# PSUM bank placement of the shared-expert up-projection tiles in the fused LSTM and mixture-of-experts kernel

A Trainium2 kernel in raw Bass, reviewed for correctness before it was run.

## The reference

~~~python
import numpy as np
import jax
import jax.numpy as jnp
def _softmax(x, axis=-1):
    return jax.nn.softmax(x, axis=axis)
def _gelu(x):
    return jax.nn.gelu(x, approximate=True)
def _silu(x):
    return jax.nn.silu(x)
def _sigmoid(x):
    return jax.nn.sigmoid(x)
def _layernorm(x, axis=-1, eps=1e-05):
    m = jnp.mean(x, axis=axis, keepdims=True)
    v = jnp.var(x, axis=axis, keepdims=True)
    return (x - m) / jnp.sqrt(v + eps)
def _scatter_add(tgt, idx, src, axis=0):
    return tgt.at[idx].add(src)
def _segment_sum(src, seg, n):
    return jax.ops.segment_sum(src, seg, n)
kernel_name = 'mk_cond_resid_d2_seqx_r4_da0455'
def setup_inputs(seed: int=0):
    np.random.seed(seed)
    _w = jnp.asarray
    def _rec_inputs():
        import jax
        import jax.numpy as jnp
        _rk = jax.random.key(seed)
        x = -0.000125 + 0.9999 * jax.random.normal(jax.random.fold_in(_rk, 1), (2, 1024, 256), jnp.float32)
        _lenS = 1024 - jax.random.randint(jax.random.fold_in(_rk, 7), (2,), 0, max(1, 1024 // 4) + 1, jnp.int32)
        _lenS2 = 1024 - jax.random.randint(jax.random.fold_in(_rk, 8), (2,), 0, max(1, 1024 // 4) + 1, jnp.int32)
        cond_1024 = -0.00493535 + 1.00056 * jax.random.normal(jax.random.fold_in(_rk, 11), (2, 256), jnp.float32)
        return (x, cond_1024)
    x, cond_1024 = _rec_inputs()
    def _L0_cond_setup():
        import jax, jax.numpy as jnp
        import numpy as np
        import math
        N, T, D, H = (64, 128, 256, 256)
        key = jax.random.key(seed)
        k1, k2, k3, k4 = jax.random.split(key, 4)
        x = jax.random.normal(k1, (N, T, D), dtype=jnp.float32)
        h0 = jax.random.normal(k2, (N, H), dtype=jnp.float32)
        Wx = jax.random.normal(k3, (D, 4 * H), dtype=jnp.float32) / math.sqrt(D)
        Wh = jax.random.normal(k4, (H, 4 * H), dtype=jnp.float32) / math.sqrt(H)
        b = jnp.zeros((4 * H,), dtype=jnp.float32)
        return {'x': x, 'h0': h0, 'Wx': Wx, 'Wh': Wh, 'b': b}
    _L0_cond_all = _L0_cond_setup()
    _L0_cond_in = {k: v for k, v in _L0_cond_all.items() if k in ('Wx', 'Wh', 'b')}
    del _L0_cond_all
    def _L1_cond_setup():
        import jax, jax.numpy as jnp
        import numpy as np
        D_MODEL = 256
        D_FF = 1024
        N_EXPERTS = 8
        TOP_K = 2
        N_SHARED = 2
        B, T = (4, 512)
        key = jax.random.key(seed)
        ks = jax.random.split(key, 9)
        Hs = D_FF // 2
        Hr = D_FF // 4
        inp = {'x': jax.random.normal(ks[0], (B, T, D_MODEL), dtype=jnp.float32), 't_emb': jax.random.normal(ks[1], (B, D_MODEL), dtype=jnp.float32), 'W_router': 0.01 * jax.random.normal(ks[2], (N_EXPERTS, 2 * D_MODEL), dtype=jnp.float32), 'router_bias': jnp.zeros((N_EXPERTS,), dtype=jnp.float32), 's_w1': 0.02 * jax.random.normal(ks[3], (N_SHARED, Hs, D_MODEL), dtype=jnp.float32), 's_w3': 0.02 * jax.random.normal(ks[4], (N_SHARED, Hs, D_MODEL), dtype=jnp.float32), 's_w2': 0.02 * jax.random.normal(ks[5], (N_SHARED, D_MODEL, Hs), dtype=jnp.float32), 'r_w1': 0.02 * jax.random.normal(ks[6], (N_EXPERTS, Hr, D_MODEL), dtype=jnp.float32), 'r_w2': 0.02 * jax.random.normal(ks[7], (N_EXPERTS, D_MODEL, Hr), dtype=jnp.float32)}
        return inp
    _L1_cond_all = _L1_cond_setup()
    _L1_cond_in = {k: v for k, v in _L1_cond_all.items() if k in ('W_router', 'router_bias', 's_w1', 's_w3', 's_w2', 'r_w1', 'r_w2')}
    del _L1_cond_all
    return {'x': x, 'cond_1024': cond_1024, 'L0_cond_Wx': _L0_cond_in['Wx'], 'L0_cond_Wh': _L0_cond_in['Wh'], 'L0_cond_b': _L0_cond_in['b'], 'L1_cond_W_router': _L1_cond_in['W_router'], 'L1_cond_router_bias': _L1_cond_in['router_bias'], 'L1_cond_s_w1': _L1_cond_in['s_w1'], 'L1_cond_s_w3': _L1_cond_in['s_w3'], 'L1_cond_s_w2': _L1_cond_in['s_w2'], 'L1_cond_r_w1': _L1_cond_in['r_w1'], 'L1_cond_r_w2': _L1_cond_in['r_w2']}
def reference(x, cond_1024, L0_cond_Wx, L0_cond_Wh, L0_cond_b, L1_cond_W_router, L1_cond_router_bias, L1_cond_s_w1, L1_cond_s_w3, L1_cond_s_w2, L1_cond_r_w1, L1_cond_r_w2):
    import jax
    import jax.numpy as jnp
    def _L0_cond_ref(x, h0, Wx, Wh, b):
        import jax, jax.numpy as jnp
        import numpy as np
        import math
        N, T, D, H = (64, 128, 256, 256)
        Hdim = h0.shape[1]
        c0 = jnp.zeros_like(h0)
        xW = jnp.einsum('ntd,dk->tnk', x, Wx) + b
        def step(carry, xw_t):
            prev_h, prev_c = carry
            a = xw_t + prev_h @ Wh
            i = jax.nn.sigmoid(a[:, :Hdim])
            f = jax.nn.sigmoid(a[:, Hdim:2 * Hdim])
            o = jax.nn.sigmoid(a[:, 2 * Hdim:3 * Hdim])
            g = jnp.tanh(a[:, 3 * Hdim:])
            next_c = f * prev_c + i * g
            next_h = o * jnp.tanh(next_c)
            return ((next_h, next_c), next_h)
        _, hs = jax.lax.scan(step, (h0, c0), xW)
        return jnp.transpose(hs, (1, 0, 2))
    def _L1_cond_ref(x, t_emb, W_router, router_bias, s_w1, s_w3, s_w2, r_w1, r_w2):
        import jax, jax.numpy as jnp
        import numpy as np
        D_MODEL = 256
        D_FF = 1024
        N_EXPERTS = 8
        TOP_K = 2
        N_SHARED = 2
        B, T = (4, 512)
        Bn, Tn, C = x.shape
        N = Bn * Tn
        x_flat = x.reshape(N, C)
        t_flat = jnp.broadcast_to(t_emb[:, None, :], (Bn, Tn, C)).reshape(N, C)
        shared_out = jnp.zeros_like(x_flat)
        for e in range(N_SHARED):
            h = jax.nn.silu(x_flat @ s_w1[e].T) * (x_flat @ s_w3[e].T)
            shared_out = shared_out + h @ s_w2[e].T
        shared_out = shared_out / N_SHARED
        router_in = jnp.concatenate([x_flat, t_flat], axis=-1)
        s = jax.nn.sigmoid((router_in @ W_router.T).astype(jnp.float32))
        sel_scores = s + router_bias
        _, topk_idx = jax.lax.top_k(sel_scores, TOP_K)
        s_sel = jnp.take_along_axis(s, topk_idx, axis=1)
        denom = jnp.sum(s_sel, axis=1, keepdims=True)
        gates = jnp.where(denom > 1e-09, s_sel / (denom + 1e-09), 1.0 / TOP_K).astype(x.dtype)
        gates_full = jnp.sum(jax.nn.one_hot(topk_idx, N_EXPERTS, dtype=x.dtype) * gates[..., None], axis=1)
        routed_out = jnp.zeros_like(x_flat)
        for e in range(N_EXPERTS):
            h = jax.nn.gelu(x_flat @ r_w1[e].T, approximate=False)
            routed_out = routed_out + h @ r_w2[e].T * gates_full[:, e:e + 1]
        out = (shared_out + routed_out) / (N_SHARED + TOP_K)
        return out.reshape(Bn, Tn, C)
    x = x + _L0_cond_ref(x, cond_1024, L0_cond_Wx, L0_cond_Wh, L0_cond_b)
    x = x + _L1_cond_ref(x, cond_1024, L1_cond_W_router, L1_cond_router_bias, L1_cond_s_w1, L1_cond_s_w3, L1_cond_s_w2, L1_cond_r_w1, L1_cond_r_w2)
    return x
_drawn_inputs = setup_inputs
def setup_inputs(seed=0):
    import zlib
    import numpy as np
    out = dict(_drawn_inputs(seed))
    spreads = {'L0_cond_b': (0.0, 0.1), 'L1_cond_router_bias': (0.0, 0.737)}
    factors = {'cond_1024': 8.0,
     'L1_cond_W_router': 8.0,
     'L1_cond_s_w1': 8.0,
     'L1_cond_s_w3': 8.0,
     'L1_cond_s_w2': 8.0,
     'L1_cond_r_w1': 5.933,
     'L1_cond_r_w2': 5.759}
    for name, (base, spread) in spreads.items():
        noise = np.random.default_rng([zlib.crc32(name.encode()), seed]).standard_normal(out[name].shape)
        drawn = base * np.exp(spread * noise) if base else spread * noise
        out[name] = jnp.asarray(drawn.astype(out[name].dtype))
    for name, factor in factors.items():
        out[name] = (out[name] * factor).astype(out[name].dtype)
    return out
~~~

## The kernel before

This version failed with a data race:

~~~text
PsumBankConflict: PSUM bank conflict (core 0): PE WRITE(up_sh) and the earlier Activation READ(up_sh) both use PSUM bank 4, partitions 0-31, and nothing orders them: the earlier instruction is Activation instruction #13 and engine PE is only synchronized with Activation instructions through #12. Two engines may not access one 2048-byte PSUM bank within the same 32-partition quadrant at the same time, reads included and whether or not their bytes overlap (here partitions 0-127 on Activation and 0-127 on PE): the bank is one single-ported RAM per partition and the hardware does not arbitrate. On trn2 the NEFF runs to completion and NRT reports TRAINIUM_NC_ERROR_TYPE_PSUM_COLLISION (NRT_EXEC_COMPLETED_WITH_ERR, code 1004), a colliding read can return corrupted data and a colliding Activation or DVE write is mostly dropped; measured for every pairing of a PE write, an Activation read or write and a DVE read or write in one block, clean across quadrants and across banks. Order the two with a semaphore wait, or put them on different banks. (neuron-cc's scheduler fences such pairs, in a pass concourse does not run; Tile serializes the accesses to each PSUM bank.)
Prior Instruction I-278 : ACT Activation wait:S[up_for_scalar]>=1 out=[dt.float32@th_set:[[128, 128], [1, 128]]] in=[dt.float32@up_sh_set:[[512, 128], [1, 128]], 0, 0.5, 0] func=ActivationFunctionType.Tanh  update:S[activated]++1
[cut]
~~~

~~~python
from contextlib import ExitStack
import numpy as np
import concourse.bass as bass
from concourse import mybir
ALU = mybir.AluOpType
ACT = mybir.ActivationFunctionType
F32 = mybir.dt.float32
F16 = mybir.dt.float16
U32 = mybir.dt.uint32
AX = mybir.AxisListType
RMAX = bass.bass_isa.ReduceOp.max
P = 128
B, T, D = 2, 1024, 256
KC = D // P
H4 = 4 * D
MC = H4 // P
HC = KC * B
GATES = MC * B
GI, FG, OG = 4 * B, 2 * B, 2 * B
PARTS = 3
NTOK = B * T
BANK = 512
TS = 64
TT = TS * B
NT = T // TS
HS = 8
PIECES = TS // HS
NE = 8
FSH = 1024
NQ = FSH // P
HR = 256
RC = HR // P
S0 = 2.0 ** 20
F_OF, GI_OF, O_OF, C_OF = 1, 2, 3, 4
LOGITS = 1
LT = 3
UP1 = {3 * q + 2: q for q in range(NQ)}
UP3 = {3 * q + 3: q for q in range(NQ)}
DOWN_SH = {3 * q + 4: q for q in range(NQ)}
R0 = 3 * NQ + 2
UP_R0 = {R0 + 4 * e: e for e in range(NE)}
UP_R1 = {R0 + 4 * e + 1: e for e in range(NE)}
GATE0 = {R0 + 4 * e + 2: e for e in range(NE)}
GATE1 = {R0 + 4 * e + 3: e for e in range(NE)}
DOWN_R0 = {R0 + 4 * e + 6: e for e in range(NE)}
DOWN_R1 = {R0 + 4 * e + 7: e for e in range(NE)}
LAST = R0 + 4 * NE + 3
def cond_resid_kernel(nc, xT, condT, wx, wh, bT, wr, rb, sw1, sw3, sw2, rw1, rw2, eye, iota, outT):
    with ExitStack() as ctx:
        def sb(name, shape, dt=F32):
            return ctx.enter_context(nc.sbuf_tensor(name, shape, dt))
        def sem(name):
            return ctx.enter_context(nc.semaphore(name))
        def bank(name, n=1):
            return ctx.enter_context(nc.psum_tensor(name, [P, n * BANK], F32))
        gates = bank("gates", 3)
        state, up_sh, up_rt, acc_lg, xw_gb = (bank(n) for n in ("state", "up_sh", "up_rt", "acc_lg", "xw_gb"))
        gi_ps = gates[:, BANK - PARTS * GI:BANK]
        f_ps = gates[:, BANK:BANK + PARTS * FG]
        o_ps = gates[:, 2 * BANK:2 * BANK + PARTS * OG]
        gif_xw = gates[:, BANK - PARTS * GI:BANK + PARTS * FG].rearrange("p (m j b) -> p m j b", j=PARTS, b=B)[:, :, 2, :]
        o_xw = o_ps.rearrange("p (m j b) -> p m j b", j=PARTS, b=B)[:, :, 2, :]
        gi_sum = gates[:, 0:GI]
        f_sum = gates[:, 2 * BANK - FG:2 * BANK]
        o_sum = gates[:, 3 * BANK - OG:3 * BANK]
        cs = state[:, 0:HC * 3].rearrange("p (c j) -> p c j", j=3)
        a1, a3 = up_sh[:, 0:TT], up_sh[:, TT:2 * TT]
        acc = acc_lg[:, 0:KC * TT]
        logits = acc_lg[:, KC * TT:KC * TT + NE]
        xw_ps, gb_ps = xw_gb[:, 0:TT], xw_gb[:, TT:2 * TT]
        x_sb = sb("x_sb", [P, KC, NTOK + TT])
        xw = sb("xw", [P, (T + TS) * GATES])
        cond_sb = sb("cond_sb", [P, HC])
        wx_sb = sb("wx_sb", [P, KC, H4])
        wh_sb = sb("wh_sb", [P, KC, H4])
        wh_hi = sb("wh_hi", [P, KC, H4], F16)
        wh_lo = sb("wh_lo", [P, KC, H4], F16)
        b_sb = sb("b_sb", [P, MC])
        b_scaled = sb("b_scaled", [P, MC])
        wr_sb = sb("wr_sb", [P, 2 * KC, NE])
        rb_sb = sb("rb_sb", [P, NE])
        sw1_sb = sb("sw1_sb", [P, KC, FSH])
        sw3_sb = sb("sw3_sb", [P, KC, FSH])
        sw2_sb = sb("sw2_sb", [P, NQ, D])
        rw1_sb = sb("rw1_sb", [P, KC, NE * HR])
        rw2_sb = sb("rw2_sb", [P, NE * RC, D])
        eye_sb = sb("eye_sb", [P, P])
        iota_sb = sb("iota_sb", [P, NE])
        wmax = sb("wmax", [P, 1])
        wtop = sb("wtop", [P, 1])
        sc = sb("sc", [P, 8])
        half_p, inv_p, w_scale = sc[:, 0:1], sc[:, 1:2], sc[:, 2:3]
        half_p4 = sb("half_p4", [P, OG])
        hw0 = sb("hw0", [P, GATES])
        hh = sb("hh", [P, KC, 2, B], F16)
        h32 = sb("h32", [P, 2, HS, HC])
        seeds = sb("seeds", [P, 2, HS, GATES])
        fac_add = sb("fac_add", [P, 2, HC, 3])
        fac, addend = fac_add[:, 0, :, :], fac_add[:, 1, :, :]
        gi_out = fac_add[:].rearrange("p a c j -> p (a c j)")[:, 2:2 + 2 * (HC * 3 - 1)].rearrange(
            "p (a z) -> p a z", a=2)[:, :, 0:HC * 3 - 2:3]
        tf = sb("tf", [P, FG])
        tc = sb("tc", [P, HC])
        c_now = sb("c_now", [P, HC])
        to = sb("to", [P, OG])
        to1 = sb("to1", [P, OG])
        cexp = sb("cexp", [P, KC, TT])
        h_part = sb("h_part", [P, KC, HS * B])
        x_new = sb("x_new", [P, KC, TT])
        xt = sb("xt", [P, KC, TT])
        rt = sb("rt", [P, 10, NE])
        m8 = sb("m8", [P, 8])
        i8 = sb("i8", [P, 8], U32)
        if8 = sb("if8", [P, 8])
        den = sb("den", [P, 6])
        gfull = sb("gfull", [P, NE])
        th = sb("th", [P, TT])
        uu = sb("uu", [P, TT])
        hid_sh = sb("hid_sh", [P, TT])
        ge = sb("ge", [P, RC, TT])
        hid_rt = sb("hid_rt", [P, 2, RC, TT])
        osb = sb("osb", [P, KC, TT])
        s_lw, s_xw0, s_in, s_mw = sem("wh_loaded"), sem("first_x_loaded"), sem("all_x_loaded"), sem("moe_weights_loaded")
        s_link, s_own = sem("vector_setup_step"), sem("vector_step_done")
        s_setup = sem("vector_setup_done")
        s_top = sem("max_over_partitions")
        s_xwp0, s_xwc0 = sem("first_xw_product"), sem("first_xw_copied")
        s_hhi, s_hlo = sem("h_hi_ready"), sem("h_lo_ready")
        s_mul, s_sum, s_tanh = sem("f_gi_o_multiplied"), sem("f_gi_o_c_summed"), sem("f_gi_o_c_tanh")
        s_piece, s_staged, s_added = sem("piece_of_steps_done"), sem("piece_staged"), sem("h_added_to_x")
        s_xt = sem("tile_copied")
        s_xwp, s_xwe = sem("xw_product"), sem("xw_copied")
        s_lg, s_lc, s_lt = sem("logits"), sem("logits_clamped"), sem("logits_tanh")
        s_chain = sem("vector_router_step")
        s_gate = sem("gates_ready")
        s_up, s_up3, s_act = sem("up_for_scalar"), sem("up_w3_done"), sem("activated")
        s_u, s_hs, s_hr = sem("silu_product"), sem("shared_hidden_ready"), sem("routed_hidden_ready")
        s_dn = sem("mixture_summed")
        s_fin, s_st, s_free = sem("tile_finished"), sem("tile_stored"), sem("output_buffer_free")
        def take_back(eng, s, n):
            eng.wait_ge(s, n)
            eng.sem_inc(s, -n)
        block = ctx.enter_context(nc.Block())
        @block.sync
        def _(sp):
            for dst, src in ((wh_sb[:], wh), (cond_sb[:], condT)):
                sp.dma_start(dst, src).then_inc(s_lw, 16)
            for dst, src in ((x_sb[:, :, 0:TT], xT[:, :, 0:TT]), (wx_sb[:], wx), (b_sb[:], bT)):
                sp.dma_start(dst, src).then_inc(s_xw0, 16)
            for dst, src in ((wr_sb[:], wr), (rb_sb[:], rb), (iota_sb[:], iota), (eye_sb[:], eye),
                             (x_sb[:, :, TT:NTOK], xT[:, :, TT:NTOK])):
                sp.dma_start(dst, src).then_inc(s_in, 16)
            for dst, src in ((sw1_sb, sw1), (sw3_sb, sw3), (sw2_sb, sw2), (rw1_sb, rw1), (rw2_sb, rw2)):
                sp.dma_start(dst[:], src).then_inc(s_mw, 16)
            with sp.Fori(0, NT + 1) as n:
                sp.sem_inc(s_free, 1)
                take_back(sp, s_fin, KC)
                sp.dma_start(outT[:, :, bass.ds(n * TT, TT)], osb[:]).then_inc(s_st, 16)
                take_back(sp, s_st, 16)
        @block.gpsimd
        def _(pool):
            g = nc.gpsimd
            g.memset(x_sb[:, :, NTOK:NTOK + TT], 0.0).then_inc(s_added, 1)
            g.memset(xt[:], 0.0).then_inc(s_xt, 1)
            pool.wait_ge(s_setup, 1)
            g.partition_all_reduce(wtop[:], wmax[:], P, RMAX).then_inc(s_top, 1)
            pool.wait_ge(s_xwc0, MC + 1)
            g.tensor_copy(seeds[:].rearrange("p a s g -> p (a s g)"), xw[:, GATES:(2 * HS + 1) * GATES]).then_inc(s_staged, 2)
            take_back(pool, s_added, 1)
            with pool.Fori(0, NT) as it:
                for q in range(PIECES):
                    pool.wait_ge(s_piece, q + 1)
                    g.tensor_tensor(h_part[:].rearrange("p k (s b) -> p k s b", b=B),
                                    h32[:, q % 2, :, :].rearrange("p s (k b) -> p k s b", b=B),
                                    inv_p.rearrange("p (k s b) -> p k s b", k=1, s=1).broadcast_to([P, KC, HS, B]),
                                    ALU.mult).then_inc(s_added, 1)
                    pool.wait_ge(s_added, 2 * q + 1)
                    g.tensor_tensor(x_new[:, :, q * HS * B:(q + 1) * HS * B], h_part[:],
                                    x_sb[:, :, bass.ds(it * TT + q * HS * B, HS * B)], ALU.add).then_inc(s_added, 1)
                    g.tensor_copy(seeds[:, q % 2, :, :].rearrange("p s g -> p (s g)"),
                                  xw[:, bass.ds(it * (TS * GATES) + ((q + 2) * HS + 1) * GATES, HS * GATES)]).then_inc(s_staged, 1)
                pool.wait_ge(s_added, 2 * PIECES)
                g.tensor_copy(xt[:], x_new[:]).then_inc(s_xt, 1)
                take_back(pool, s_piece, PIECES)
                take_back(pool, s_added, 2 * PIECES)
        @block.scalar
        def _(act):
            activation = nc.scalar.activation
            nc.scalar.preload_act_table(ACT.Gelu)
            def mixture(s, xw_at=None):
                if s == LT:
                    act.wait_ge(s_lc, 1)
                    activation(rt[:, 1, :], rt[:, 0, :], ACT.Tanh, scale=-1.0 / 64).then_inc(s_lt, 1)
                if s in UP1:
                    act.wait_ge(s_up, UP1[s] + 1)
                    activation(th[:], a1, ACT.Tanh, scale=0.5).then_inc(s_act, 1)
                if s in UP3 and xw_at is not None:
                    m = UP3[s]
                    act.wait_ge(s_xwp, m + 1)
                    activation(xw_at[:, :, m * B:(m + 1) * B], xw_ps.rearrange("p (t b) -> p t b", b=B), ACT.Identity,
                               bias=b_scaled[:, m:m + 1], scale=S0 * (2.0 if m < KC else 1.0)).then_inc(s_xwe, 1)
                if s in UP_R1:
                    act.wait_ge(s_up, NQ + UP_R1[s] + 1)
                    activation(ge[:], up_rt[:, 0:RC * TT].rearrange("p (c t) -> p c t", c=RC), ACT.Gelu).then_inc(s_act, 1)
            with act.Fori(0, NT) as it:
                xw_at = xw[:, bass.ds((it + 1) * (TS * GATES), TS * GATES)].rearrange("p (t g) -> p t g", g=GATES)
                for s in range(TS):
                    act.wait_ge(s_sum, 4 * s + F_OF)
                    activation(tf[:], f_sum, ACT.Tanh, scale=0.5 / S0).then_inc(s_tanh, 1)
                    act.wait_ge(s_sum, 4 * s + GI_OF)
                    activation(gi_out, gi_sum.rearrange("p (g c) -> p g c", g=2), ACT.Tanh, scale=0.5 / S0).then_inc(s_tanh, 1)
                    act.wait_ge(s_sum, 4 * s + O_OF)
                    activation(to[:], o_sum, ACT.Tanh, scale=0.5 / S0).then_inc(s_tanh, 1)
                    act.wait_ge(s_sum, 4 * s + C_OF)
                    activation(tc[:], cs[:, :, 2], ACT.Tanh, scale=0.5).then_inc(s_tanh, 1)
                    mixture(s, xw_at)
                take_back(act, s_sum, 4 * TS)
                take_back(act, s_up, NQ + NE)
                take_back(act, s_xwp, NQ)
                take_back(act, s_lc, 1)
            for s in range(LAST + 1):
                mixture(s)
        @block.vector
        def _(dve):
            v = nc.vector
            done = [0]
            def link(ins):
                done[0] += 1
                ins.then_inc(s_link, 1)
                dve.wait_ge(s_link, done[0])
            dve.wait_ge(s_lw, 32)
            v.tensor_reduce(wmax[:], wh_sb[:], AX.XY, ALU.max, apply_absolute_value=True).then_inc(s_setup, 1)
            dve.wait_ge(s_top, 1)
            link(v.tensor_scalar(sc[:, 3:4], wtop[:], 2.0 ** -40, None, ALU.max))
            link(v.tensor_scalar(sc[:, 4:5].bitcast(U32), sc[:, 3:4].bitcast(U32), 0x7F800000, None, ALU.bitwise_and))
            link(v.reciprocal(sc[:, 5:6], sc[:, 4:5]))
            link(v.tensor_scalar(sc[:, 6:7], sc[:, 5:6], 2.0 ** 13, S0, ALU.mult, ALU.min))
            link(v.tensor_scalar(w_scale, sc[:, 6:7], S0 / 2.0 ** 15, None, ALU.max))
            link(v.tensor_scalar(inv_p, w_scale, 1.0 / S0, None, ALU.mult))
            link(v.reciprocal(sc[:, 7:8], inv_p))
            link(v.tensor_scalar(half_p, sc[:, 7:8], 0.5, None, ALU.mult))
            link(v.tensor_copy(half_p4[:], half_p.broadcast_to([P, OG])))
            for lo, hi, more in ((0, D, 2.0), (D, H4, 1.0)):
                scaled = xw[:, 0:KC * (hi - lo)].rearrange("p (k n) -> p k n", k=KC)
                link(v.tensor_scalar(wh_hi[:, :, lo:hi], wh_sb[:, :, lo:hi], w_scale, more, ALU.mult, ALU.mult))
                link(v.tensor_scalar(scaled, wh_sb[:, :, lo:hi], w_scale, more, ALU.mult, ALU.mult))
                link(v.tensor_tensor(wh_lo[:, :, lo:hi], scaled, wh_hi[:, :, lo:hi], ALU.subtract))
            dve.wait_ge(s_xw0, 48)
            for m in range(MC):
                dve.wait_ge(s_xwp0, m + 1)
                v.tensor_scalar(xw[:, 0:TS * GATES].rearrange("p (t g) -> p t g", g=GATES)[:, :, m * B:(m + 1) * B],
                                (up_sh, up_rt)[m % 2][:, 0:TT].rearrange("p (t b) -> p t b", b=B),
                                b_sb[:, m:m + 1], S0 * (2.0 if m < KC else 1.0), ALU.add, ALU.mult).then_inc(s_xwc0, 1)
            link(v.tensor_scalar(b_scaled[:, 0:KC], b_sb[:, 0:KC], 2.0 * S0, None, ALU.mult))
            link(v.tensor_scalar(b_scaled[:, KC:MC], b_sb[:, KC:MC], S0, None, ALU.mult))
            dve.wait_ge(s_xwp0, MC + 1)
            dve.wait_ge(s_xwc0, MC)
            link(v.tensor_scalar(hw0[:], acc_lg[:, 0:GATES], S0, None, ALU.mult))
            link(v.tensor_scalar(hw0[:, 0:HC], hw0[:, 0:HC], 2.0, None, ALU.mult))
            v.tensor_tensor(xw[:, 0:GATES], xw[:, 0:GATES], hw0[:], ALU.add).then_inc(s_xwc0, 1)
            dve.wait_ge(s_xwc0, MC + 1)
            v.tensor_copy(gif_xw, xw[:, 0:GI + FG].rearrange("p (m b) -> p m b", b=B))
            v.tensor_copy(o_xw, xw[:, GI + FG:GATES].rearrange("p (m b) -> p m b", b=B))
            link(v.memset(fac_add[:], 1.0))
            link(v.memset(fac[:, :, 0], 0.0))
            link(v.memset(c_now[:], 0.0))
            link(v.tensor_copy(cexp[:].rearrange("p k (t b) -> p k t b", b=B),
                               cond_sb[:].rearrange("p (k o b) -> p k o b", k=KC, o=1).broadcast_to([P, KC, TS, B])))
            link(v.memset(x_new[:], 0.0))
            v.memset(hh[:], 0.0).then_inc(s_hhi, 1)
            v.memset(hw0[:], 0.0).then_inc(s_hlo, 1)
            lg, nl, e, num, dn, sg, mask, t0, t1, t2 = (rt[:, j, :] for j in range(10))
            total, guarded, inverse, weight, share, half = (den[:, j:j + 1] for j in range(6))
            def mixture(s, ch):
                def chain(ins):
                    ch[0] += 1
                    ins.then_inc(s_chain, 1)
                def chained():
                    dve.wait_ge(s_chain, ch[0])
                if s == LOGITS:
                    dve.wait_ge(s_lg, 1)
                    v.tensor_scalar(lg, logits, 80.0, -80.0, ALU.min, ALU.max).then_inc(s_lc, 1)
                if s == 4:
                    dve.wait_ge(s_lt, 1)
                    chain(v.tensor_scalar(num, nl, 1.0, None, ALU.add))
                    chain(v.tensor_scalar(dn, nl, -1.0, 1.0, ALU.mult, ALU.add))
                    chained()
                    chain(v.reciprocal(t0, dn))
                if s == 5:
                    chained()
                    chain(v.tensor_tensor(e, num, t0, ALU.mult))
                    chained()
                    chain(v.tensor_tensor(t0, e, e, ALU.mult))
                if s in (7, 8):
                    chained()
                    chain(v.tensor_tensor(e, t0, t0, ALU.mult))
                    chained()
                    chain(v.tensor_tensor(t0, e, e, ALU.mult))
                if s == 10:
                    chained()
                    chain(v.tensor_scalar(t1, t0, 1.0, None, ALU.add))
                    chained()
                    chain(v.reciprocal(sg, t1))
                if s == 11:
                    chained()
                    chain(v.tensor_tensor(t0, sg, rb_sb[:], ALU.add))
                    chained()
                    chain(v.max(m8[:], t0))
                if s == 13:
                    chained()
                    chain(v.max_index(i8[:], m8[:], t0))
                    chained()
                    chain(v.tensor_copy(if8[:], i8[:]))
                if s == 14:
                    chained()
                    chain(v.tensor_scalar(t1, iota_sb[:], if8[:, 0:1], None, ALU.is_equal))
                    chained()
                    chain(v.scalar_tensor_tensor(mask, iota_sb[:], if8[:, 1:2], t1, ALU.is_equal, ALU.add))
                if s == 16:
                    chained()
                    chain(v.tensor_tensor(t0, sg, mask, ALU.mult))
                    chained()
                    chain(v.tensor_reduce(total, t0, AX.X, ALU.add))
                if s == 17:
                    chained()
                    chain(v.tensor_scalar(guarded, total, 1e-9, None, ALU.add))
                    chain(v.tensor_scalar(share, total, 1e-9, 0.25, ALU.is_gt, ALU.mult))
                    chain(v.tensor_scalar(half, total, 1e-9, 0.125, ALU.is_le, ALU.mult))
                if s == 19:
                    chained()
                    chain(v.reciprocal(inverse, guarded))
                    chain(v.tensor_scalar(t1, mask, half, None, ALU.mult))
                if s == 20:
                    chained()
                    chain(v.tensor_tensor(weight, inverse, share, ALU.mult))
                    chained()
                    v.scalar_tensor_tensor(gfull[:], t0, weight, t1, ALU.mult, ALU.add).then_inc(s_gate, 1)
                if s in UP3:
                    q = UP3[s]
                    dve.wait_ge(s_act, q + 1)
                    v.scalar_tensor_tensor(uu[:], th[:], 1.0, a1, ALU.add, ALU.mult).then_inc(s_u, 1)
                    dve.wait_ge(s_up3, q + 1)
                    dve.wait_ge(s_u, q + 1)
                    v.scalar_tensor_tensor(hid_sh[:], uu[:], 1.0 / 16, a3, ALU.mult, ALU.mult).then_inc(s_hs, 1)
                for step, half_of in ((GATE0, 0), (GATE1, 1)):
                    if s in step:
                        ex = step[s]
                        dve.wait_ge(s_act, NQ + ex + 1)
                        v.tensor_tensor(hid_rt[:, ex % 2, half_of, :], ge[:, half_of, :], gb_ps, ALU.mult).then_inc(s_hr, 1)
                if s == LAST:
                    dve.wait_ge(s_dn, 1)
                    dve.wait_ge(s_free, 1)
                if s in (LAST, LAST + 1):
                    k = s - LAST
                    v.tensor_tensor(osb[:, k, :], acc[:, k * TT:(k + 1) * TT], xt[:, k, :], ALU.add).then_inc(s_fin, 1)
            def parts(ps):
                return ps.rearrange("p (m j b) -> p m b j", j=PARTS, b=B)
            with dve.Fori(0, NT):
                ch = [0]
                for s in range(TS):
                    piece, at = s // HS, s % HS
                    dve.wait_ge(s_mul, 3 * s + F_OF)
                    v.tensor_reduce(f_sum.rearrange("p (m b) -> p m b", b=B), parts(f_ps), AX.X, ALU.add).then_inc(s_sum, 1)
                    dve.wait_ge(s_mul, 3 * s + GI_OF)
                    v.tensor_reduce(gi_sum.rearrange("p (m b) -> p m b", b=B), parts(gi_ps), AX.X, ALU.add).then_inc(s_sum, 1)
                    dve.wait_ge(s_tanh, 4 * s + F_OF)
                    v.scalar_tensor_tensor(addend[:, :, 2], tf[:], 1.0, c_now[:], ALU.add, ALU.mult).then_inc(s_own, 1)
                    dve.wait_ge(s_mul, 3 * s + O_OF)
                    v.tensor_reduce(o_sum.rearrange("p (m b) -> p m b", b=B), parts(o_ps), AX.X, ALU.add).then_inc(s_sum, 1)
                    dve.wait_ge(s_tanh, 4 * s + GI_OF)
                    dve.wait_ge(s_own, 3 * s + 1)
                    v.tensor_tensor_scan(cs.rearrange("p c j -> p (c j)"), fac.rearrange("p c j -> p (c j)"),
                                         addend.rearrange("p c j -> p (c j)"), 0.0, ALU.mult, ALU.add).then_inc(s_sum, 1)
                    if at == 0:
                        dve.wait_ge(s_staged, piece + 1)
                    v.tensor_copy(gif_xw, seeds[:, piece % 2, at, 0:GI + FG].rearrange("p (m b) -> p m b", b=B))
                    dve.wait_ge(s_tanh, 4 * s + O_OF)
                    v.scalar_tensor_tensor(to1[:], to[:], 1.0, half_p4[:], ALU.add, ALU.mult).then_inc(s_own, 1)
                    v.tensor_copy(o_xw, seeds[:, piece % 2, at, GI + FG:GATES].rearrange("p (m b) -> p m b", b=B))
                    dve.wait_ge(s_tanh, 4 * s + C_OF)
                    dve.wait_ge(s_own, 3 * s + 2)
                    ht = to1[:].rearrange("p (k b) -> p k b", b=B), tc[:].rearrange("p (k b) -> p k b", b=B)
                    v.tensor_tensor(hh[:, :, 0, :], *ht, ALU.mult).then_inc(s_hhi, 1)
                    h_now = h32[:, piece % 2, at, :]
                    v.tensor_tensor(h_now, to1[:], tc[:], ALU.mult).then_inc(s_own, 1)
                    ins = v.tensor_scalar(c_now[:], cs[:, :, 2], 0.5, None, ALU.mult)
                    if at == HS - 1:
                        ins.then_inc(s_piece, 1)
                    dve.wait_ge(s_own, 3 * s + 3)
                    v.tensor_tensor(hh[:, :, 1, :], h_now.rearrange("p (k b) -> p k b", b=B), hh[:, :, 0, :],
                                    ALU.subtract).then_inc(s_hlo, 1)
                    mixture(s, ch)
                take_back(dve, s_mul, 3 * TS)
                take_back(dve, s_tanh, 4 * TS)
                take_back(dve, s_own, 3 * TS)
                take_back(dve, s_staged, PIECES)
                take_back(dve, s_chain, ch[0])
                for sem_, n in ((s_lg, 1), (s_lt, 1), (s_act, NQ + NE), (s_up3, NQ), (s_u, NQ), (s_dn, 1), (s_free, 1)):
                    take_back(dve, sem_, n)
            ch = [0]
            for s in range(LAST + 2):
                mixture(s, ch)
        @block.tensor
        def _(pe):
            mm = nc.tensor.matmul
            def low(ps, m0, n):
                for j in range(n):
                    for c in range(KC):
                        at = (j * PARTS + 1) * B
                        mm(ps[:, at:at + B], wh_lo[:, c, (m0 + j) * P:(m0 + j + 1) * P], hh[:, c, 0, :],
                           start=(j == 0 and c == 0), stop=False, skip_group_check=True)
            def high(ps, m0, n):
                for j in range(n):
                    for c in range(KC):
                        at = j * PARTS * B
                        last = mm(ps[:, at:at + 2 * B], wh_hi[:, c, (m0 + j) * P:(m0 + j + 1) * P], hh[:, c, :, :],
                                  start=False, stop=True, skip_group_check=True)
                return last
            def product(ps, w, at):
                for c in range(KC):
                    last = mm(ps, w[:, c, at:at + P], xt[:, c, :], start=(c == 0), stop=(c == KC - 1))
                return last
            def down(w, hid, first, last):
                for k in range(KC):
                    ins = mm(acc[:, k * TT:(k + 1) * TT], w[:, k * P:(k + 1) * P], hid, start=(first and k == 0), stop=last,
                             skip_group_check=True)
                return ins
            def mixture(s, x_next=None):
                if s == LOGITS:
                    take_back(pe, s_xt, 1)
                    pe.wait_ge(s_in, 16 * 5)
                    for c in range(KC):
                        mm(logits, xt[:, c, :], wr_sb[:, c, :], start=(c == 0), stop=False)
                    for c in range(KC):
                        last = mm(logits, cexp[:, c, :], wr_sb[:, KC + c, :], start=False, stop=(c == KC - 1))
                    last.then_inc(s_lg, 1)
                    pe.wait_ge(s_mw, 16 * 5)
                if s in UP1:
                    q = UP1[s]
                    if q >= 1:
                        pe.wait_ge(s_hs, q)
                    product(a1, sw1_sb, q * P).then_inc(s_up, 1)
                    if x_next is not None:
                        if q >= 1:
                            pe.wait_ge(s_xwe, q)
                        mm(xw_ps, wx_sb[:, 0, q * P:(q + 1) * P], x_next(0), start=True, stop=False)
                if s in UP3:
                    q = UP3[s]
                    product(a3, sw3_sb, q * P).then_inc(s_up3, 1)
                    if x_next is not None:
                        mm(xw_ps, wx_sb[:, 1, q * P:(q + 1) * P], x_next(1), start=False, stop=True).then_inc(s_xwp, 1)
                if s in DOWN_SH:
                    q = DOWN_SH[s]
                    pe.wait_ge(s_hs, q + 1)
                    down(sw2_sb[:, q, :], hid_sh[:], q == 0, False)
                if s in UP_R0:
                    ex = UP_R0[s]
                    if ex == 0:
                        take_back(pe, s_gate, 1)
                        if x_next is not None:
                            pe.wait_ge(s_xwe, NQ)
                    else:
                        pe.wait_ge(s_hr, RC * ex)
                    mm(gb_ps, gfull[:, ex:ex + 1].broadcast_to([P, P]), eye_sb[:], start=True, stop=True)
                    product(up_rt[:, 0:TT], rw1_sb, ex * HR)
                if s in UP_R1:
                    ex = UP_R1[s]
                    product(up_rt[:, TT:2 * TT], rw1_sb, ex * HR + P).then_inc(s_up, 1)
                for step, half_of in ((DOWN_R0, 0), (DOWN_R1, 1)):
                    if s in step:
                        ex = step[s]
                        pe.wait_ge(s_hr, RC * ex + half_of + 1)
                        last = down(rw2_sb[:, ex * RC + half_of, :], hid_rt[:, ex % 2, half_of, :], False, s == LAST)
                        if s == LAST:
                            last.then_inc(s_dn, 1)
            pe.wait_ge(s_xw0, 48)
            for m in range(MC):
                if m >= 2:
                    pe.wait_ge(s_xwc0, m - 1)
                for c in range(KC):
                    last = mm((up_sh, up_rt)[m % 2][:, 0:TT], wx_sb[:, c, m * P:(m + 1) * P], x_sb[:, c, 0:TT],
                              start=(c == 0), stop=(c == KC - 1))
                last.then_inc(s_xwp0, 1)
            pe.wait_ge(s_lw, 32)
            for m in range(MC):
                for c in range(KC):
                    last = mm(acc_lg[:, m * B:(m + 1) * B], wh_sb[:, c, m * P:(m + 1) * P],
                              cond_sb[:, c * B:(c + 1) * B], start=(c == 0), stop=(c == KC - 1))
            last.then_inc(s_xwp0, 1)
            with pe.Fori(0, NT) as it:
                def x_next(c):
                    return x_sb[:, c, bass.ds((it + 1) * TT, TT)]
                for s in range(TS):
                    pe.wait_ge(s_hhi, s + 1)
                    low(f_ps, 4, 2)
                    low(gi_ps, 0, 4)
                    pe.wait_ge(s_hlo, s + 1)
                    high(f_ps, 4, 2).then_inc(s_mul, 1)
                    high(gi_ps, 0, 4).then_inc(s_mul, 1)
                    low(o_ps, 6, 2)
                    high(o_ps, 6, 2).then_inc(s_mul, 1)
                    mixture(s, x_next)
                take_back(pe, s_hhi, TS)
                take_back(pe, s_hlo, TS)
                take_back(pe, s_xwe, NQ)
                take_back(pe, s_hs, NQ)
                take_back(pe, s_hr, RC * NE)
            for s in range(LAST + 1):
                mixture(s)
def kernel(x, cond_1024, L0_cond_Wx, L0_cond_Wh, L0_cond_b, L1_cond_W_router, L1_cond_router_bias,
           L1_cond_s_w1, L1_cond_s_w3, L1_cond_s_w2, L1_cond_r_w1, L1_cond_r_w2):
    import concourse.bacc as bacc
    from concourse.bass_utils import run_bass_kernel_spmd
    def rows(a):
        a = np.asarray(a)
        return np.ascontiguousarray(a.reshape(a.shape[0] // P, P, -1).transpose(1, 0, 2))
    def gate_order(a):
        a = np.asarray(a)
        return np.concatenate([a[..., 3 * D:], a[..., :3 * D]], axis=-1)
    s_w1, s_w3, s_w2, r_w1, r_w2 = (np.asarray(a) for a in (L1_cond_s_w1, L1_cond_s_w3, L1_cond_s_w2, L1_cond_r_w1, L1_cond_r_w2))
    arrays = {
        "xT": rows(np.asarray(x).transpose(2, 1, 0).reshape(D, NTOK)),
        "condT": rows(np.asarray(cond_1024).T).reshape(P, HC),
        "wx": rows(gate_order(L0_cond_Wx)),
        "wh": rows(gate_order(L0_cond_Wh)),
        "bT": np.ascontiguousarray(gate_order(L0_cond_b).reshape(MC, P).T),
        "wr": rows(np.asarray(L1_cond_W_router).T),
        "rb": np.ascontiguousarray(np.broadcast_to(np.asarray(L1_cond_router_bias), (P, NE))),
        "sw1": rows(s_w1.reshape(FSH, D).T),
        "sw3": rows(s_w3.reshape(FSH, D).T),
        "sw2": rows(s_w2.transpose(0, 2, 1).reshape(FSH, D)),
        "rw1": rows(r_w1.reshape(NE * HR, D).T),
        "rw2": rows(r_w2.transpose(0, 2, 1).reshape(NE * HR, D)),
        "eye": np.eye(P, dtype=np.float32),
        "iota": np.ascontiguousarray(np.broadcast_to(np.arange(NE, dtype=np.float32), (P, NE))),
    }
    nc = bacc.Bacc("TRN2", target_bir_lowering=False, num_devices=1)
    args = [nc.dram_tensor(n, a.shape, mybir.dt.from_np(a.dtype), kind="ExternalInput").ap() for n, a in arrays.items()]
    args.append(nc.dram_tensor("outT", (P, KC, TT + NTOK), F32, kind="ExternalOutput").ap())
    cond_resid_kernel(nc, *args)
    r = run_bass_kernel_spmd(nc, [arrays], core_ids=[0])
    got = r.results[0]["outT"][:, :, TT:]
    return np.ascontiguousarray(got.transpose(1, 0, 2).reshape(D, T, B).transpose(2, 1, 0))
~~~

## The change

The kernel runs a 1024-step LSTM and, in the gaps between its steps, the mixture of experts for the previous 64-step tile. The revision puts the two shared-expert up-projections in separate PSUM banks, so that TensorE can form the w3 product while ScalarE still reads the w1 product for its tanh. The bank used for w3 belongs to the routed experts, whose slots begin only after the last shared slot, so no extra bank is needed.

~~~diff
--- before.py
+++ after.py
@@ -63,9 +63,9 @@
         gi_sum = gates[:, 0:GI]
         f_sum = gates[:, 2 * BANK - FG:2 * BANK]
         o_sum = gates[:, 3 * BANK - OG:3 * BANK]
         cs = state[:, 0:HC * 3].rearrange("p (c j) -> p c j", j=3)
-        a1, a3 = up_sh[:, 0:TT], up_sh[:, TT:2 * TT]
+        a1, a3 = up_sh[:, 0:TT], up_rt[:, 0:TT]
         acc = acc_lg[:, 0:KC * TT]
         logits = acc_lg[:, KC * TT:KC * TT + NE]
         xw_ps, gb_ps = xw_gb[:, 0:TT], xw_gb[:, TT:2 * TT]
         x_sb = sb("x_sb", [P, KC, NTOK + TT])
~~~

## The check

The check is the build for the chip, then a run in the instruction-level simulator with its race detector on. The run must end, and the outputs must be finite and agree with the reference within bounds. The ways it can end:

A. it passes
B. a data race: two accesses to the same memory (SBUF, PSUM or DRAM) that nothing orders, a PSUM bank conflict among them
C. a semaphore race: a wait that different increments can meet, or an increment or clear that is not ordered with a wait and can change what the wait sees
D. deadlock or hang: instructions wait on each other for ever, whether the build finds the cycle, the simulator stops, or the run times out
E. NaN or inf turns up in an output or on the way
F. wrong values: finite, but they differ from the reference by more than the check allows
G. a read of memory that was never written or still holds another tile's data, or an access out of bounds
H. the build refuses the kernel: no space, an operand or instruction that the hardware rules do not allow, or a check of the builder such as low-precision accumulation
I. the chip stops the program with an error

## The review, before the run

PSUM is full: `gates` holds banks 0-2, `state` 3, `up_sh` 4, `up_rt` 5, `acc_lg` 6 and `xw_gb` 7. The change moves `a3` from bank 4 to bank 5, so every user of both banks needs a fresh look.

**Bank 4 (`a1`).**
- PE writes at s=3q+2. ACT reads after `s_up`. DVE reads after `dve.wait_ge(s_act, q + 1)`.
- The next PE write waits `pe.wait_ge(s_hs, q)`. That increment comes from the DVE instruction after the `uu` read, and DVE had already waited for the tanh.
- The w3 product at s=3q+3 no longer touches this bank, so the reported pair is gone.

**Bank 5 (`a3` and routed).**
- Setup uses it for odd m, read by DVE. PE reaches s=3 only through `s_hhi`, which DVE raises after `dve.wait_ge(s_xwc0, MC)`.
- `a3` of q+1 comes after UP1 of q+1, which waited for `hid_sh` of q, the only reader of `a3`.
- The last `a3` is at s=24. DOWN_SH at s=25 waits `s_hs` >= 8, and the first routed write is at s=26.
- For routed reuse, `pe.wait_ge(s_hr, RC * ex)` follows both gate products, which waited for the Gelu.
- Into the next trip, the last Gelu read (e=7) is covered by `s_hr` >= 16 at s=61, before `a3` at s=3.
- Each product closes its group before another `start` in the bank, so clearing the whole bank's written bits (the Trainium skill, "PSUM — Partial Sum Buffer") loses no partial sum.

**Bank 6.** DVE reads the logits at s=1. The first `down` waits `s_hs` >= 1, from a later DVE instruction. Only k=0 of the first `down` has `start`, so k=1 finds clear bits and overwrites. The `acc` reads at s=61 and 62 precede the DVE step-63 increment that PE needs next trip. In the tail, `s_xt` carries that order through `s_piece`.

**Bank 7.** `xw_ps` is guarded by `s_xwe`. The first `gb_ps` write waits `s_xwe` >= NQ. The next trip's `xw_ps` write follows `s_hr` = 16.

**Banks 0-3.** The `s_mul`, `s_sum` and `s_tanh` counts per step (3, 4, 4) match the offsets. PE's next `low` follows `s_hhi`, which follows all four ACT reads. The earlier run had already completed steps 0 to 2.

**SBUF reuse.** `th`, `ge`, `hid_sh`, `hid_rt` and `gfull` are each rewritten only after a wait that leads back to the last reader. For example, GATE0 of e+2 waits on an ACT result that needs PE's UP_R1 of e+2, issued after DOWN_R1 of e. `h32` and `seeds` follow `s_staged` and `s_piece`: piece p waits p+1, so Pool has finished q=p-2. `xt` is replaced after the eighth `s_piece`, past the DVE reads at s=62. `osb` is guarded by `s_free`, which SP raises again only after the store.

**Counts over trips.** `s_xt` gets 1+16 increments and 17 take-backs. `s_act` gets 8+8, taken back as NQ+NE. `s_own` gets 3 per step. `s_staged` starts 2 ahead and stays so. Each taken-back semaphore has one waiting engine. The tail starts from zero on all mixture counters, and LAST=61 with LAST+1=62 fits in 64 slots.

**Indices and uninitialised reads.** `xw` is read up to time step 1040 of 1088. `x_next` reaches the zeroed 128-column pad. The first MoE tile is zeros and its output is sliced off.

**Numerics.** The scan gives 2c, and `uu` gives twice silu, so the 1/16 is right for /2/4. Router gates carry the 1/4. The sigmoid by five squarings costs a few 1e-6, so a top-2 flip over 2048 tokens is unlikely.

**Least trusted.** Pool rewrites `h_part` for q+1 with no wait on the `x_new` add of q that reads it. This is a same-engine, same-partition write after read, and each core takes its instructions in order. The page "GPSIMD Engine Reference" warns only of reads across cores. Second is `take_back`, whose decrement can run beside the producer's next increment. The two commute, and later waits belong to the engine that decremented.

Chances: A 77%, B 8%, C 4%, D 2%, E 1%, F 5%, G 1%, H 1%, I 1%.

Forecast: A

## The result

The version failed with a data race.

~~~text
RaceCondition: Single-core race (core 0)
WRITE(h_part) without proper synchronization with prior op READ(h_part) which is Pool instruction #12, but this WRITE is only synchronized with Pool instructions through #11.
Prior Instruction I-102 :  PL TensorTensor out=[dt.float32@x_new_set:[[256, 128], [128, 2], [1, 16]]] in=[dt.float32@h_part_set:[[32, 128], [1, 32]], dt.float32@x_sb_set:R[Pool_tmp_107][[4352, 128], [2176, 2], [1, 16]]] op=AluOpType.add  update:S[h_added_to_x]++1
Current Instruction I-119 :  PL TensorTensor wait:S[piece_of_steps_done]>=2 out=[dt.float32@h_part_set:[[32, 128], [1, 32]]] in=[dt.float32@h32_set+32:[[64, 128], [2, 2], [4, 8], [1, 2]], dt.float32@sc_set+1:[[8, 128], [0, 2], [0, 8], [0, 2]]] op=AluOpType.mult  update:S[h_added_to_x]++1
~~~

## The repair

A later version passed the same check. Against the failing version:

~~~diff
--- before.py
+++ after.py
@@ -105,7 +105,7 @@
         to = sb("to", [P, OG])
         to1 = sb("to1", [P, OG])
         cexp = sb("cexp", [P, KC, TT])
-        h_part = sb("h_part", [P, KC, HS * B])
+        h_part = sb("h_part", [P, 2, KC, HS * B])
         x_new = sb("x_new", [P, KC, TT])
         xt = sb("xt", [P, KC, TT])
         rt = sb("rt", [P, 10, NE])
@@ -170,12 +170,12 @@
             with pool.Fori(0, NT) as it:
                 for q in range(PIECES):
                     pool.wait_ge(s_piece, q + 1)
-                    g.tensor_tensor(h_part[:].rearrange("p k (s b) -> p k s b", b=B),
+                    g.tensor_tensor(h_part[:, q % 2].rearrange("p k (s b) -> p k s b", b=B),
                                     h32[:, q % 2, :, :].rearrange("p s (k b) -> p k s b", b=B),
                                     inv_p.rearrange("p (k s b) -> p k s b", k=1, s=1).broadcast_to([P, KC, HS, B]),
                                     ALU.mult).then_inc(s_added, 1)
                     pool.wait_ge(s_added, 2 * q + 1)
-                    g.tensor_tensor(x_new[:, :, q * HS * B:(q + 1) * HS * B], h_part[:],
+                    g.tensor_tensor(x_new[:, :, q * HS * B:(q + 1) * HS * B], h_part[:, q % 2],
                                     x_sb[:, :, bass.ds(it * TT + q * HS * B, HS * B)], ALU.add).then_inc(s_added, 1)
                     g.tensor_copy(seeds[:, q % 2, :, :].rearrange("p s g -> p (s g)"),
                                   xw[:, bass.ds(it * (TS * GATES) + ((q + 2) * HS + 1) * GATES, HS * GATES)]).then_inc(s_staged, 1)
~~~

## Which parts matter

Each of these was run through the same check:

- only the part of the repair at lines 108 to 108 (from `h_part = sb("h_part", [P, KC, HS * B])`) of the failing version: was refused by the build ("ValueError: Input dims and shape must have the same length. input_dims = [["p"], ["k"], ["s", "b"]], input_shape = [128, 2, 2, 16] /   line 540, in kernel: cond_resid_kernel(nc, *args) /   line 160, in cond_resid_kernel: @block.gpsimd")
- only the part of the repair at lines 173 to 173 (from `g.tensor_tensor(h_part[:].rearrange("p k (s b) -> p k s b", b=B),`) of the failing version: was refused by the build ("ValueError: Input dims and shape must have the same length. input_dims = [["p"], ["k"], ["s", "b"]], input_shape = [128, 16] /   line 540, in kernel: cond_resid_kernel(nc, *args) /   line 160, in cond_resid_kernel: @block.gpsimd")
- only the part of the repair at lines 178 to 178 (from `g.tensor_tensor(x_new[:, :, q * HS * B:(q + 1) * HS * B], h_part[:],`) of the failing version: was refused by the build ("AssertionError: tensor_tensor free size mismatch: AP[0] has 32 elements per partition, AP[1] has 16 elements per partition /   line 540, in kernel: cond_resid_kernel(nc, *args) /   line 160, in cond_resid_kernel: @block.gpsimd")
- the repair without its part at lines 108 to 108 (from `h_part = sb("h_part", [P, KC, HS * B])`) of the failing version: was refused by the build ("ValueError: Input dims and shape must have the same length. input_dims = [["p"], ["k"], ["s", "b"]], input_shape = [128, 16] /   line 540, in kernel: cond_resid_kernel(nc, *args) /   line 160, in cond_resid_kernel: @block.gpsimd")
- the repair without its part at lines 173 to 173 (from `g.tensor_tensor(h_part[:].rearrange("p k (s b) -> p k s b", b=B),`) of the failing version: was refused by the build ("ValueError: Input dims and shape must have the same length. input_dims = [["p"], ["k"], ["s", "b"]], input_shape = [128, 2, 2, 16] /   line 540, in kernel: cond_resid_kernel(nc, *args) /   line 160, in cond_resid_kernel: @block.gpsimd")
- the repair without its part at lines 178 to 178 (from `g.tensor_tensor(x_new[:, :, q * HS * B:(q + 1) * HS * B], h_part[:],`) of the failing version: was refused by the build ("AssertionError: tensor_tensor free size mismatch: AP[0] has 32 elements per partition, AP[1] has 64 elements per partition /   line 540, in kernel: cond_resid_kernel(nc, *args) /   line 160, in cond_resid_kernel: @block.gpsimd")

## Why

The fault is in the Pool loop, in lines that the change did not touch. `h_part` is a single buffer. For each piece q, one `g.tensor_tensor` writes it with the product of `h32` and `inv_p`. The wait `pool.wait_ge(s_added, 2 * q + 1)` follows, and a second `g.tensor_tensor` reads `h_part[:]` into `x_new`. The next piece then overwrites `h_part` after only `pool.wait_ge(s_piece, q + 1)`.

The message fixes the pieces. The current write carries `wait:S[piece_of_steps_done]>=2`, so q+1 = 2 and q = 1. The prior read writes `x_new_set` at offset 0, which is q = 0.

What Pool knows at that point can be counted:
- The multiply of q = 0 raises `s_added` to 1, and Pool waits for 1. The tool's "through #11" is that multiply.
- The add of q = 0 raises `s_added` to 2. Nothing waits for 2 before the multiply of q = 1, so the add, #12, is left uncovered.
- `s_piece` reaches 2 with VectorE's `c_now` write of step 15. Its only wait on Pool for piece 1 is `s_staged` >= 2, and the setup copy already met that with `.then_inc(s_staged, 2)`. So `s_piece` >= 2 carries nothing about Pool's work on q = 0.

By the same count the later pieces of a trip are also open. For q = 2, the route through VectorE reaches only the staging copy of q = 0, not the add of q = 1. The first piece of the next trip is closed by `pool.wait_ge(s_added, 2 * PIECES)`. The run stopped at the first pair, so the later ones are a reading of the code.

The version before has the same Pool lines. It stopped at TensorE's w3 write of step 3, against Activation #13: twelve step tanhs for steps 0 to 2, then the one in `UP1` at step 2. That is well before step 15, so the bank conflict hid this race. The move of `a3` plays no part in it: the repaired version keeps that placement and passes.

The repair gives `h_part` a second half and uses `h_part[:, q % 2]` in both the multiply and the add. The multiply of q then overwrites what the add of q-2 read. Before the add of q-1, Pool waited for `s_added` >= 2(q-1)+1 = 2q-1. Exactly 2q-1 increments exist through the multiply of q-1, and the add of q-2 is among them. Across trips, the wait for 16 covers q = 0 and q = 1. So the write is ordered by an existing wait, which cures the race and does not merely silence the check.

All three lines of the repair are needed together. Each line alone, and each pair of lines, was refused by the build over shapes or element counts. Those runs therefore say nothing about the race line by line.

A wait `pool.wait_ge(s_added, 2 * q)` before the multiply should also order the pair while keeping one buffer; it was not run.

## On a chip

Harm on a chip is not shown and looks unlikely: both instructions cover the same 128 partitions, and the Trainium skill's "GPSIMD Engine Reference" says that each core starts an instruction when it has finished its share of the one before, and its warning there is of reading what a different core wrote. Here a staging copy and the `s_piece` wait also lie between the read and the overwrite. No measurement of this write after read is shown, so what is established is that the checker objects.

## The review in hindsight

The review named the cause exactly but chose another letter. Under "Least trusted" it wrote "Pool rewrites `h_part` for q+1 with no wait on the `x_new` add of q that reads it". It then closed the doubt with "This is a same-engine, same-partition write after read, and each core takes its instructions in order", and left B at 8%.

What it assumed unchecked is that the race detector accepts program order on one engine. An argument about hardware order was used to answer a question about the check. The code pointed the other way: Pool waits on its own `s_added` before the add, VectorE waits on its own `s_link`, `s_own` and `s_chain`, and even the overwrite of `c_now` comes after `dve.wait_ge(s_own, 3 * s + 2)`, which covers its same-engine reader at 3s+1.

The review also had the numbers for the route through VectorE. It noted that piece p waits for `s_staged` p+1, so Pool has finished q = p-2. For the multiply of q = 1 that gives p = 1, which covers no Pool piece at all.

Its account of the moved bank held: the repaired version keeps `a3` in `up_rt` and passes.

## What to carry to other kernels

For a scratch buffer that one engine writes and reads in a loop, check the overwrite on the next trip as well as the read after the write: this detector wants a semaphore wait or an explicit drain for a write after read even within one engine. Count which increment the last wait before the overwrite proves, and follow any route through another engine with numbers, since credit given in advance can meet its wait without proving the work in question. After a repair, review the code past the point where the earlier run stopped, because the first race reported can hide a later one in lines that nobody changed.
